# A change to a kernel

A Trainium2 kernel in raw Bass. Each change is traced through the code before it is run; then its result is given, and at the end why.

## The inputs

From the reference program:

~~~python
kernel_name = 'mk_decoder_postln_d4_seqx_r8_5be4a2'
~~~

The reference program's inputs, by name, type and shape:

~~~text
x: float32 [4, 256, 128]
ctx_1024: float32 [4, 512, 128]
mask_BxS2_bf1: bool [4, 512]
L0_attn_mask: int32 [1, 1, 256, 256]
L0_attn_w_kvc: float32 [128, 128]
L0_attn_b_kvc: float32 [128]
L0_attn_w_kvu: float32 [128, 256]
L0_attn_b_kvu: float32 [256]
L0_attn_w_qc: float32 [128, 32]
L0_attn_b_qc: float32 [32]
L0_attn_w_qu: float32 [32, 128]
L0_attn_b_qu: float32 [128]
L0_attn_w_o: float32 [128, 128]
L0_attn_b_o: float32 [128]
L0_xattn_g_x: float32 [128]
L0_xattn_b_x: float32 [128]
L0_xattn_g_l: float32 [128]
L0_xattn_b_l: float32 [128]
L0_xattn_w_q: float32 [128, 512]
L0_xattn_w_kv: float32 [128, 1024]
L0_xattn_w_out: float32 [512, 128]
L0_xattn_g_o: float32 [128]
L0_xattn_b_o: float32 [128]
L0_ffn_Wg: float32 [128, 8]
L0_ffn_bg: float32 [8]
L0_ffn_We: float32 [8, 128, 128]
L0_ffn_be: float32 [8, 128]
L1_attn_Wq: float32 [128, 128]
L1_attn_Wk: float32 [128, 128]
L1_attn_Wv: float32 [128, 128]
L1_attn_Wo: float32 [128, 128]
L1_attn_lambda_q1: float32 [4]
L1_attn_lambda_k1: float32 [4]
L1_attn_lambda_q2: float32 [4]
L1_attn_lambda_k2: float32 [4]
L1_attn_subln_g: float32 [8]
L1_xattn_Wq_w: float32 [128, 128]
L1_xattn_Wq_b: float32 [128]
L1_xattn_Wk_w: float32 [128, 128]
L1_xattn_Wk_b: float32 [128]
L1_xattn_Wv_w: float32 [128, 128]
L1_xattn_Wv_b: float32 [128]
L1_ffn_Wqkv: float32 [6, 128, 3072]
L1_ffn_q_scale: float32 [6, 64]
L1_ffn_k_scale: float32 [6, 64]
L1_ffn_Wo: float32 [6, 1024, 128]
L1_ffn_ln_g: float32 [6, 128]
L1_ffn_ln_b: float32 [6, 128]
L1_ffn_W1: float32 [6, 128, 682]
L1_ffn_b1: float32 [6, 682]
L1_ffn_W2: float32 [6, 341, 128]
L1_ffn_b2: float32 [6, 128]
L2_attn_Wq: float32 [128, 128]
L2_attn_bq: float32 [128]
L2_attn_Wk: float32 [128, 128]
L2_attn_bk: float32 [128]
L2_attn_Wv: float32 [128, 128]
L2_attn_bv: float32 [128]
L2_attn_Wp: float32 [8, 8]
L2_xattn_w_cq: float32 [128]
L2_xattn_b_cq: float32 []
L2_xattn_w_c: float32 [128]
L2_xattn_b_c: float32 []
L2_xattn_w_q: float32 [128]
L2_xattn_b_q: float32 []
L2_xattn_W_l: float32 [128, 512]
L2_xattn_b_l: float32 [128]
L2_ffn_Wg: float32 [128, 8]
L2_ffn_bg: float32 [8]
L2_ffn_W1: float32 [8, 128, 512]
L2_ffn_b1: float32 [8, 512]
L2_ffn_W2: float32 [8, 512, 128]
L2_ffn_b2: float32 [8, 128]
L3_attn_Wq: float32 [128, 128]
L3_attn_bq: float32 [128]
L3_attn_Wk: float32 [128, 128]
L3_attn_bk: float32 [128]
L3_attn_Wv: float32 [128, 128]
L3_attn_bv: float32 [128]
L3_attn_Wp: float32 [128, 128]
L3_attn_bp: float32 [128]
L3_xattn_Wv: float32 [128, 128]
L3_xattn_Wk: float32 [128, 128]
L3_xattn_Wq: float32 [128, 128]
L3_xattn_Wo: float32 [128, 128]
L3_xattn_bo: float32 [128]
L3_ffn_ln_g: float32 [128]
L3_ffn_ln_b: float32 [128]
L3_ffn_Wr: float32 [128, 7]
L3_ffn_W1: float32 [7, 128, 512]
L3_ffn_W3: float32 [7, 128, 512]
L3_ffn_W2: float32 [7, 512, 128]
L3_ffn_W1s: float32 [128, 512]
L3_ffn_W3s: float32 [128, 512]
L3_ffn_W2s: float32 [512, 128]
~~~

## The kernel

This version passes the check below. Parts that the changes do not touch are left out, as marked.

~~~python
from contextlib import ExitStack
import numpy as np
import concourse.bass as bass
from concourse import mybir
F32 = mybir.dt.float32
BF16 = mybir.dt.bfloat16
I32 = mybir.dt.int32
U32 = mybir.dt.uint32
U8 = mybir.dt.uint8
ALU = mybir.AluOpType
ACT = mybir.ActivationFunctionType
AX = mybir.AxisListType
P = 128
D = 128
B = 4
S = 256
# ... lines 17 to 31 left out
    def done(self, name, turn=0):
        return self.sem, turn * len(self.names) + self.place[name]
# ... lines 34 to 39 left out
    chip.lasting[name] = Steps(of.sem, names, of.begun + of.turn) if of else Steps(chip.stay.enter_context(chip.nc.semaphore(name)), names)
# ... lines 41 to 55 left out
def tail_dve(nc, eng, chip, t, dve, pool, turn, addend, residual, seq=None, of=""):
# ... lines 57 to 72 left out
def tail_pool(nc, eng, chip, t, dve, pool, turn, of=""):
# ... lines 74 to 85 left out
        self.before, self.by = self.value, by
# ... lines 87 to 104 left out
    def done(self, name):
        return self.count.of(self.place[name])
def counted(chip, name, by=1):
    if name not in chip.counts:
        chip.counts[name] = Count(chip.stay.enter_context(chip.nc.semaphore(name)))
# ... lines 110 to 113 left out
MISC = 7
class Strips:
    def __init__(self, nc, chip, ctx, label, NH, NK, turn_at=None):
# ... lines 117 to 153 left out
    def pair(self, b, g, u):
        return (b * self.G + g) * self.U + u
    def bank(self, b, g, u, i):
        return (2 * self.pair(b, g, u) + i) % 3
# ... lines 158 to 190 left out
    nc.gpsimd.memset(h.q[:, :, PAIR:B, :], 0.0).then_inc(*h.padded_q.one())
def strips_pad_keys(nc, chip, h, i):
    n = PAIR * h.NK // 512
    for x in range(n):
# ... lines 195 to 201 stand in the diff
        n = 2 * h.pair(b, g, u) + i
        if i == 0 and u == 0 and g == 0:
            eng.wait_ge(*h.heads_in[b].of(0))
        if n >= 3:
            eng.wait_ge(*h.maxed.of(n - 3))
    def scoresT_free(t, u, i):
        b, g = h.group(t)
        n = 2 * h.pair(b, g, u) + i
# ... lines 210 to 213 left out
    def masks(slot, u):
        if h.here(slot):
            for i in range(2):
                scores_free(slot, u, i)
                nc.tensor.matmul(ps[:, h.bank(*h.group(slot), u, i), :], chip.ident_b[:, :],
                                 mask[0].rearrange("p t k -> p (t k)"), start=True, stop=False)
        if h.here(slot - LAG):
            for i in range(2):
                scoresT_free(slot - LAG, u, i)
                nc.tensor.matmul(ps[:, 3 + h.bank(*h.group(slot - LAG), u, i), :], chip.ident_b[:, :], mask[1].rearrange("p t k -> p (t k)"), start=True, stop=False)
    def scores(t, u, i, p):
        (b, g), (j, _, s0) = h.group(t), h.quad(u)
        s, bank = s0 + i, h.bank(b, g, u, i)
        if p == 0 and mask is None:
# ... lines 228 to 230 left out
        out = nc.tensor.matmul(ps[:, bank, p * S:(p + 1) * S], h.q[strip, g, b, qt * P:(qt + 1) * P], h.k[strip, g, b, key:key + S],
                               start=mask is None, stop=mask is None or p == 1, tile_position=(STRIP * s, 0))
        if p == 1:
            out.then_inc(*h.scored.one())
# ... lines 235 to 240 stand in the diff
        strip = slice(STRIP * s, STRIP * s + STRIP)
        out = nc.tensor.matmul(ps[:, 3 + h.bank(b, g, u, i), p * S:(p + 1) * S], h.k[strip, g, b, kt * P:(kt + 1) * P], h.q[strip, g, b, :],
                               start=mask is None, stop=mask is None or p == 1, tile_position=(STRIP * s, 0))
        if p == 1:
            out.then_inc(*h.scoredT.one())
    def values(t, kt):
        b, g = h.group(t)
        if kt == 0:
            eng.wait_ge(*h.exped.of(2 * h.pair(b, g, h.last) + 1))
            if g == 0 and b % PAIR == 0:
                eng.wait_ge(*v_ready(b // PAIR))
            if t:
                eng.wait_ge(*h.copied.of(t - 1))
        for s in range(STRIPS):
            at = STRIP * s
            last = nc.tensor.matmul(ps[at:at + STRIP, 6, 0:S], h.v[:, b, kt, vhead(STRIPS * g + s), :],
# ... lines 257 to 260 left out
    def shift(b, m):
        eng.wait_ge(*h.maxed.of(2 * h.pair(b, 2 * m + 1, h.last) + 1))
        for qt in range(QT):
            last = nc.tensor.transpose(ps[0:2 * STRIPS, MISC, qt * P:(qt + 1) * P], h.nm[:, b, m, qt, :], chip.ident[:, :])
        last.then_inc(*h.turned.one())
    def heads(b, m):
        eng.wait_ge(*h.copied.of(b * h.G + 2 * m + 1))
        for g in range(2):
            for qt in range(QT):
                at = qt * S + g * P
                last = nc.tensor.transpose(ps[:, MISC, at:at + P], h.oT[:, b % 2, 2 * m + g, qt * P:(qt + 1) * P], chip.ident[:, :])
# ... lines 272 to 275 left out
    for slot in range(h.slots):
        for u in range(h.U):
            if mask is not None:
                masks(slot, u)
            elif slot < LAG:
                for i in range(2):
                    scores_free(slot, u, i)
                    nc.tensor.matmul(ps[:, h.bank(*h.group(slot), u, i), :], chip.ident_b[:, :],
                                     chip.ident_b[:, :].unsqueeze(1).to_broadcast([P, 4, P]), start=True, stop=True)
# ... lines 285 to 292 left out
            if (slot, u) in h.misc:
# ... lines 294 to 298 left out
                shift(b, m) if kind == "shift" else heads(b, m) if kind == "heads" else late(kind, b)
            if early is not None:
                early(slot, u)
def strips_act(nc, eng, chip, h, attT=None):
    ps = chip.ps
    for slot in range(h.slots):
        for u in range(h.U):
            t = slot - LAG
            if h.here(t):
                (b, g), (j, s0, _) = h.group(t), h.quad(u)
                for i in range(2):
                    n = 2 * h.pair(b, g, u) + i
# ... lines 311 to 321 left out
            if h.misc.get((slot, u), ("", 0, 0))[0] == "turn":
                b = h.misc[slot, u][1]
                eng.wait_ge(*h.crossed.of(b))
                nc.scalar.activation(attT[:, b % 2, :], ps[:, MISC, 0:S], ACT.Copy).then_inc(*h.uncrossed.one())
def strips_dve(nc, eng, chip, h, c, heads_of, addend, late=None):
    ps = chip.ps
    def maxima(t, u):
        (b, g), (j, _, s0) = h.group(t), h.quad(u)
        for i in range(2):
            bank = h.bank(b, g, u, i)
            eng.wait_ge(*h.scored.of(2 * h.pair(b, g, u) + i))
# ... lines 333 to 338 left out
    def shift(b, m):
# ... lines 340 to 343 left out
        nc.vector.tensor_copy(h.shift[:, n % 2, :], ps[0:2 * STRIPS, MISC, 0:S]).then_inc(*h.shifted.one())
    def heads(b, m):
        eng.wait_ge(*h.headed.of(b * h.GP + m))
        o = ps[:, MISC, :].rearrange("p (t h c) -> p t h c", t=QT, c=STRIP)
# ... lines 348 to 376 left out
    for slot in range(h.slots):
        for u in range(h.U):
# ... lines 379 to 387 left out
            if late is not None:
                late(slot, u)
# ... lines 390 to 401 left out
def strips_turn(nc, eng, chip, h, b, att):
    for qt in range(QT):
        last = nc.tensor.transpose(chip.ps[:, MISC, qt * P:(qt + 1) * P], att[:, qt, :], chip.ident[:, :])
    last.then_inc(*h.crossed.one())
def strips_out(nc, eng, chip, h, b, attT, wo, bo):
    eng.wait_ge(*h.uncrossed.of(b))
    for qt in range(QT):
        out = chip.ps[:, MISC, qt * P:(qt + 1) * P]
        last = nc.tensor.matmul(out, attT[:, b % 2, qt * P:(qt + 1) * P], wo, start=True, stop=bo is None)
        if bo is not None:
            last = nc.tensor.matmul(out, chip.ones[0:1, 0:P], bo, start=False, stop=True)
    last.then_inc(*h.projected.one())
def turn_tokens(nc, chip, bank, i):
# ... lines 415 to 420 stand in the diff
    "L1_attn_Wq": (P, D), "L1_attn_Wk": (P, D), "L1_attn_Wv": (P, D), "L1_attn_Wo": (P, D),
    "L2_attn_Wq": (P, D), "L2_attn_Wk": (P, D), "L2_attn_Wv": (P, D),
    "L2_ffn_Wg": (P, 8), "L2_ffn_b2": (8, D),
    "L3_attn_Wq": (P, D), "L3_attn_Wk": (P, D), "L3_attn_Wv": (P, D), "L3_attn_Wp": (P, D),
# ... lines 425 to 460 left out
def context_stage(nc, chip):
    with ExitStack() as ctx:
# ... lines 463 to 480 left out
        def _(eng):
            nc.vector.tensor_copy(fp(chip.ident_b), fp(chip.ident))
# ... lines 483 to 487 left out
def l0_attn(nc, chip):
    with ExitStack() as ctx:
# ... lines 490 to 500 left out
        ps, w = chip.ps, chip.w
# ... lines 502 to 504 left out
        dve = stepped(chip, "first_dve", ["mask", "maskb", "xT0", "cols", "scaled", "bv", "maskT", "low0", "k0", "v0", "v1"])
# ... lines 506 to 549 left out
        def _(eng):
            nc.vector.tensor_scalar(fp(mf), w["L0_attn_mask"], 0, MASKED, ALU.is_equal, ALU.mult).then_inc(*dve.end("mask"))
            eng.wait_ge(*dve.done("mask"))
# ... lines 553 to 575 left out
            def late(slot, u):
# ... lines 577 to 579 left out
            strips_dve(nc, eng, chip, h, c, heads_of, lambda b: ps[:, MISC, 0:S].rearrange("p (t d) -> p t d", t=QT), late)
        @block.tensor
        def _(eng):
# ... lines 583 to 592 left out
            def k(i, bank):
                nc.tensor.matmul(ps[:, bank, :], fp(wk), latent[:, i, :], start=True, stop=True).then_inc(*pe.end(f"k{i}"))
            def v(i, bank):
                for x in range(PAIR * QT):
                    last = nc.tensor.matmul(ps[:, bank, x * P:(x + 1) * P], latent[:, i, x * P:(x + 1) * P], wv, start=True, stop=True)
# ... lines 598 to 603 stand in the diff
            nc.tensor.matmul(ps[0:32, 6, 3:4], w["L0_attn_b_qc"], one, start=True, stop=True).then_inc(*pe.end("cols"))
            eng.wait_ge(*dve.done("mask"))
            for kt in range(QT):
                for qt in range(QT):
                    last = nc.tensor.transpose(ps[:, 2 + kt, qt * P:(qt + 1) * P], mf[:, qt, kt * P:(kt + 1) * P], chip.ident[:, :])
            last.then_inc(*pe.end("maskT"))
            eng.wait_ge(*dve.done("xT0"))
            latents(0)
            eng.wait_ge(*dve.done("low0"))
            q(0, 0)
            eng.wait_ge(*act.done("latent0"))
# ... lines 615 to 620 stand in the diff
                    eng.wait_ge(*act.done("xT1"))
                    latents(1)
                if (slot, u) == (1, 0):
                    eng.wait_ge(*act.done("low1"))
                    q(1, 4)
# ... lines 626 to 629 left out
                    eng.wait_ge(*act.done("k1"))
                    eng.wait_ge(*dve.done("v1"))
            def late(kind, b):
                if kind == "turn":
                    strips_turn(nc, eng, chip, h, b, heads_of(b).rearrange("p t h c -> p t (h c)"))
# ... lines 635 to 640 stand in the diff
        h = Strips(nc, chip, ctx, "l3x", 16, S2, turn_at=16 // STRIPS + 6)
        c = Closing(nc, chip, ctx, "l3x", h)
        xT = sb("xT", [P, B // PAIR, PAIR * S])
        q1, k1 = sb("q1", [P, B // PAIR, PAIR * S]), sb("k1", [P, B // PAIR, PAIR * S2])
        wq, wk = sb("wq", [P, D]), sb("wk", [P, D])
        att, attT = sb("att", [P, 2, QT, 16, 8]), sb("attT", [P, 2, S])
        ps, w = chip.ps, chip.w
# ... lines 648 to 683 left out
        def _(eng):
# ... lines 685 to 693 left out
            def late(slot, u):
# ... lines 695 to 700 left out
            strips_dve(nc, eng, chip, h, c, heads_of, lambda b: ps[:, MISC, 0:S].rearrange("p (t d) -> p t d", t=QT), late)
        @block.tensor
        def _(eng):
# ... lines 704 to 712 left out
            k(0, 5)
            k(1, 6)
            eng.wait_ge(*dve.done("xT0"))
            nc.tensor.matmul(ps[:, 7, :], fp(wq), xT[:, 0, :], start=True, stop=True).then_inc(*pe.end("q0"))
# ... lines 717 to 722 stand in the diff
                if (slot, u) == (0, 0):
                    eng.wait_ge(*act.done("xT1"))
                    nc.tensor.matmul(ps[:, 5, :], fp(wq), xT[:, 1, :], start=True, stop=True).then_inc(*pe.end("q1"))
                if (slot, u) == (0, 2):
# ... lines 727 to 736 left out
                    eng.wait_ge(*dve.done("v3"))
            def late(kind, b):
                if kind == "turn":
                    strips_turn(nc, eng, chip, h, b, heads_of(b).rearrange("p t h c -> p t (h c)"))
# ... lines 741 to 746 stand in the diff
        h = Strips(nc, chip, ctx, "l2a", 16, S)
        c = Closing(nc, chip, ctx, "l2a", h)
        pairs, N = range(B // PAIR), PAIR * S
        block_diag, bv = sb("block_diag", [P, STRIPS, h.hd, h.G]), sb("bv", [P, 16, 8])
# ... lines 751 to 753 left out
        ps, w = chip.ps, chip.w
# ... lines 755 to 790 left out
        def _(eng):
# ... lines 792 to 811 left out
            def late(slot, u):
# ... lines 813 to 815 left out
            strips_dve(nc, eng, chip, h, c, heads_of, lambda b: heads_of(b).rearrange("p t h c -> p t (h c)"), late)
        @block.tensor
        def _(eng):
# ... lines 819 to 827 left out
            nc.tensor.matmul(ps[:, 7, 0:D], chip.ones[0:1, 0:P], w["L2_attn_bv"], start=True, stop=True).then_inc(*pe.end("bv"))
            eng.wait_ge(*act.done("q0_0"))
            nc.tensor.matmul(ps[:, 0, :], mixed, q0[:, 0, :], start=True, stop=True).then_inc(*pe.end("q1_0"))
            eng.wait_ge(*dve.done("k0_0"))
# ... lines 832 to 837 stand in the diff
                    eng.wait_ge(*act.done("xT1"))
                    nc.tensor.matmul(ps[:, 5, :], w["L2_attn_Wq"], xT[:, 1, :], start=True, stop=True).then_inc(*pe.end("q0_1"))
                    nc.tensor.matmul(ps[:, 6, :], w["L2_attn_Wk"], xT[:, 1, :], start=True, stop=True).then_inc(*pe.end("k0_1"))
                if (slot, u) == (1, 0):
                    eng.wait_ge(*act.done("q0_1"))
                    nc.tensor.matmul(ps[:, 4, :], mixed, q0[:, 1, :], start=True, stop=True).then_inc(*pe.end("q1_1"))
                    eng.wait_ge(*act.done("k0_1"))
                    nc.tensor.matmul(ps[:, 5, :], mixed, k0[:, 1, :], start=True, stop=True).then_inc(*pe.end("k1_1"))
                if (slot, u) == (1, 1):
                    v(1, 6)
# ... lines 848 to 854 stand in the diff
        sb = lambda n, s, dt=F32: ctx.enter_context(nc.sbuf_tensor(f"l1a_{n}", s, dt))
        G = 32 // STRIPS
        h = Strips(nc, chip, ctx, "l1a", 32, S, turn_at=G + 8)
        c = Closing(nc, chip, ctx, "l1a", h)
# ... lines 859 to 869 left out
        ps, w = chip.ps, chip.w
# ... lines 871 to 911 left out
        def _(eng):
# ... lines 913 to 938 left out
            def late(slot, u):
# ... lines 940 to 945 left out
                for b in range(B):
                    at = (slot - b * h.G - h.G, u)
                    if at == (5, 1):
# ... lines 949 to 951 left out
                        pair = heads_of(b).rearrange("p t (h two) c -> p (t h) two c", two=2)
                        nc.vector.scalar_tensor_tensor(fp(diff).rearrange("p t h c -> p (t h) c"), pair[:, :, 1, :], neglam[:, 0:1],
                                                       pair[:, :, 0, :], ALU.mult, ALU.add).then_inc(*diffs.one())
# ... lines 955 to 969 left out
            strips_dve(nc, eng, chip, h, c, heads_of, lambda b: ps[:, MISC, 0:S].rearrange("p (t d) -> p t d", t=QT), late)
        @block.tensor
        def _(eng):
            def project(i, m, banks):
                for n, name in enumerate(("qk"[m], "qk"[m] + "swap")):
                    nc.tensor.matmul(ps[:, banks[n], :], weights[:, m, n, :], xT[:, i, :], start=True, stop=True).then_inc(*pe.end(f"{name}{i}"))
            def v(i, bank):
                for x in range(PAIR * QT):
# ... lines 978 to 983 stand in the diff
            eng.wait_ge(*pool.done("k"))
# ... lines 985 to 990 stand in the diff
                    eng.wait_ge(*act.done("xT1"))
                    project(1, 0, (5, 6))
                if (slot, u) == (0, 1):
                    project(1, 1, (7, 4))
                if (slot, u) == (1, 1):
                    eng.wait_ge(*dve.done("qsin1"))
                    v(1, 6)
                if (slot, u) == (2, 0):
                    eng.wait_ge(*dve.done("ksin1"))
                if (slot, u) == (LAG - 1, 1):
# ... lines 1001 to 1011 stand in the diff
    for i in range(PAIR):
        eng.wait_ge(*ready(i))
        nc.vector.tensor_tensor(fp(t[i].y), addend(i), residual(i), ALU.add).then_inc(*dve.end(f"sum{i}"))
    for i in range(PAIR):
# ... lines 1016 to 1038 left out
def l3_attn(nc, chip):
    with ExitStack() as ctx:
# ... lines 1041 to 1043 left out
        pe_s, dve_s, act_s, pool_s, _ = stage_sems(nc, ctx, "l3a")
# ... lines 1045 to 1048 left out
        ps, w = chip.ps, chip.w
        both = lambda *names: [f"{n}{i}" for i in range(PAIRS) for n in names]
# ... lines 1051 to 1056 left out
        bank = {"q0": 0, "q1": 1, "k0": 2, "k1": 3, "v0": 4, "v1": 5, "kv0": 6, "kv1": 7, "oT0": 0, "oT1": 1, "y0": 2, "y1": 3}
# ... lines 1058 to 1141 left out
        def _(eng):
# ... lines 1143 to 1180 left out
            inputs(0)
            inputs(1)
            products(0)
            attended(0)
            products(1)
# ... lines 1186 to 1191 stand in the diff
        self.n, self.tiles = n, tiles
        self.m, self.eq, self.best = sb("m", [P, tiles]), sb("eq", [P, tiles, n]), sb("best", [P, tiles])
def pick_steps(p):
    return [p + s for s in ("max", "eq", "cand", "best", "pick")]
def pick_first(nc, eng, chip, k, dve, b, p, v, out):
# ... lines 1197 to 1226 left out
def l0_ffn(nc, chip):
    E, TILES, AHEAD = 8, B * QT, 3
    with ExitStack() as ctx:
        sb = lambda n, s: ctx.enter_context(nc.sbuf_tensor(f"l0f_{n}", s, F32))
        pe_s, dve_s, act_s, pool_s, _ = stage_sems(nc, ctx, "l0f")
# ... lines 1232 to 1237 left out
        ps, w = chip.ps, chip.w
# ... lines 1239 to 1255 left out
        both = lambda n: ps[:, 2 * (n % AHEAD):2 * (n % AHEAD) + 2, :]
# ... lines 1257 to 1335 left out
        def _(eng):
# ... lines 1337 to 1375 left out
            for n in range(TILES):
                mixed(n)
                if n + AHEAD < TILES:
                    experts(n + AHEAD)
# ... lines 1380 to 1385 stand in the diff
        pe_s, dve_s, act_s, pool_s, _ = stage_sems(nc, ctx, "l1x")
        xT, qT, rest = sb("xT", [P, B, S]), sb("qT", [P, B, S]), sb("rest", [P, B, QT, D])
        kT, v = sb("kT", [P, B, S2]), sb("v", [P, B, CT, D])
        nm, den, rden = sb("nm", [P, B, QT]), sb("den", [P, B, QT]), sb("rden", [P, B, QT])
        pr, prT = sb("pr", [P, 2, QT, S2]), sb("prT", [P, 2, QT, CT, P])
        y, stats, mv, rstd = sb("y", [P, 2, QT, D]), sb("stats", [P, B, QT, 6]), sb("mv", [P, B, QT, 2]), sb("rstd", [P, B, QT])
        ps, w = chip.ps, chip.w
# ... lines 1393 to 1401 left out
        pair = lambda b: 2 * (b % 2)
# ... lines 1403 to 1415 left out
        def _(eng):
# ... lines 1417 to 1422 left out
            def weights(b):
# ... lines 1424 to 1426 left out
                for qt in range(QT):
                    last = nc.scalar.activation(pr[:, b % 2, qt, :], ps[:, pair(b) + qt, :], ACT.Exp, bias=nm[:, b, qt:qt + 1],
                                                accum_out=den[:, b, qt:qt + 1])
                last.then_inc(*act.end(f"exp{b}"))
            def turned(b):
# ... lines 1432 to 1434 left out
                nc.scalar.activation(prT[:, b % 2, 0, :, :].rearrange("p t q -> p (t q)"), ps[:, pair(b), :], ACT.Copy).then_inc(*act.end(f"c{b}"))
# ... lines 1436 to 1452 left out
        def _(eng):
# ... lines 1454 to 1460 left out
            def maxima(b):
                eng.wait_ge(*pe.done(f"s{b}"))
                nc.vector.tensor_reduce(nm[:, b, :], ps[:, pair(b):pair(b) + 2, :], AX.X, ALU.max, negate=True).then_inc(*dve.end(f"nm{b}"))
            def turned(b):
# ... lines 1465 to 1469 left out
                nc.vector.tensor_copy(prT[:, b % 2, 1, :, :].rearrange("p t q -> p (t q)"), ps[:, pair(b) + 1, :]).then_inc(*dve.end(f"c{b}"))
# ... lines 1471 to 1518 left out
        def _(eng):
# ... lines 1520 to 1542 left out
            def scores(b):
# ... lines 1544 to 1550 left out
                for qt in range(QT):
                    last = nc.tensor.matmul(ps[:, pair(b) + qt, :], qT[:, b, qt * P:(qt + 1) * P], kT[:, b, :], start=True, stop=True)
                last.then_inc(*pe.end(f"s{b}"))
            def turned(b):
                eng.wait_ge(*act.done(f"exp{b}"))
                for qt in range(QT):
                    for kt in range(CT):
                        last = nc.tensor.transpose(ps[:, pair(b) + qt, kt * P:(kt + 1) * P], pr[:, b % 2, qt, kt * P:(kt + 1) * P], chip.ident[:, :])
# ... lines 1559 to 1584 left out
            scores(2)
            outputs(0)
            scores(3)
            outputs(1)
            turned(2)
# ... lines 1590 to 1595 stand in the diff
        pe_s, dve_s, act_s, pool_s, _ = stage_sems(nc, ctx, "l2x")
        xT, xw, rest = sb("xT", [P, B, S]), sb("xw", [P, B, S]), sb("rest", [P, B, QT, D])
        bsum, nm, den, rden, top = sb("bsum", [P, 1]), sb("nm", [P, B, QT]), sb("den", [P, B, QT]), sb("rden", [P, B, QT]), sb("top", [P, B, QT])
        pr, prT = sb("pr", [P, 2, QT, S2]), sb("prT", [P, 2, QT, CT, P])
        att, xatt = sb("att", [P, 2, S]), sb("xatt", [P, 2, S])
# ... lines 1601 to 1603 left out
        ps, w = chip.ps, chip.w
# ... lines 1605 to 1618 left out
        pair = lambda b: 2 * (b % 2)
# ... lines 1620 to 1636 left out
        def _(eng):
# ... lines 1638 to 1642 left out
            def weights(b):
# ... lines 1644 to 1646 left out
                for qt in range(QT):
                    last = nc.scalar.activation(pr[:, b % 2, qt, :], ps[:, pair(b) + qt, :], ACT.Exp, bias=nm[:, b, qt:qt + 1],
# ... lines 1649 to 1653 left out
            def turned(b):
# ... lines 1655 to 1657 left out
                nc.scalar.activation(prT[:, b % 2, 0, :, :].rearrange("p t q -> p (t q)"), ps[:, pair(b), :], ACT.Copy).then_inc(*act.end(f"c{b}"))
# ... lines 1659 to 1682 left out
        def _(eng):
# ... lines 1684 to 1689 left out
            def scored(b):
                eng.wait_ge(*pe.done(f"s{b}"))
                nc.vector.tensor_reduce(nm[:, b, :], ps[:, pair(b):pair(b) + 2, :], AX.X, ALU.max, negate=True).then_inc(*dve.end(f"nm{b}"))
# ... lines 1693 to 1708 left out
            def turned(b):
# ... lines 1710 to 1712 left out
                nc.vector.tensor_copy(prT[:, b % 2, 1, :, :].rearrange("p t q -> p (t q)"), ps[:, pair(b) + 1, :]).then_inc(*dve.end(f"c{b}"))
# ... lines 1714 to 1785 left out
        def _(eng):
# ... lines 1787 to 1790 left out
            def scores(b):
# ... lines 1792 to 1795 left out
                for qt in range(QT):
                    nc.tensor.matmul(ps[:, pair(b) + qt, :], xw[:, b, qt * P:(qt + 1) * P], chip.ctxT[:, b, :], start=True, stop=True)
# ... lines 1798 to 1804 left out
                last.then_inc(*pe.end(f"s{b}"))
            def row(b):
                eng.wait_ge(*dve.done(f"top{b}"))
                for qt in range(QT):
# ... lines 1809 to 1814 stand in the diff
                        last = nc.tensor.transpose(ps[:, pair(b) + qt, kt * P:(kt + 1) * P], pr[:, b % 2, qt, kt * P:(kt + 1) * P], chip.ident[:, :])
                last.then_inc(*pe.end(f"t{b}"))
            def to_all(b):
                eng.wait_ge(*dve.done(f"rowmax{b}"))
# ... lines 1819 to 1870 left out
            to_all(3)
            sums(2)
            attended(2)
            sums(3)
# ... lines 1875 to 1880 stand in the diff
    ITEMS, N = PAIRS * QT, B * PAIRS * QT
    with ExitStack() as ctx:
        sb = lambda n, s, dt=F32: ctx.enter_context(nc.sbuf_tensor(f"l0x_{n}", s, dt))
        sem = lambda n: ctx.enter_context(nc.semaphore(f"l0x_{n}"))
# ... lines 1885 to 1891 left out
        mask_u8, mask, first_row = sb("mask_u8", [1, B, S2], U8), sb("mask", [P, B, S2], BF16), sb("first_row", [P, P], BF16)
# ... lines 1893 to 1895 left out
        ps, w = chip.ps, chip.w
# ... lines 1897 to 1924 left out
        def _(eng):
            nc.gpsimd.memset(fp(first_row), 0.0)
            nc.gpsimd.memset(fp(mask), 0.0).then_inc(masks, 1)
# ... lines 1928 to 1957 left out
        def _(eng):
# ... lines 1959 to 2050 left out
            nc.vector.tensor_scalar(mask[0:1, :, :], fp(mask_u8), 0, MASKED, ALU.is_equal, ALU.mult).then_inc(rows_set, 1)
# ... lines 2052 to 2088 left out
        def _(eng):
# ... lines 2090 to 2109 left out
            for n in range(N + 1):
                b, i = n // ITEMS, n % ITEMS
                names = [k for k in (INPUTS[i] if b + 1 < B else []) if k[0] == "v"]
                early = names[:1] if len(names) > 1 else []
                for name in early:
# ... lines 2115 to 2119 left out
                for name in names[len(early):]:
                    values(name, b + 1)
        @block.tensor
        def _(eng):
# ... lines 2124 to 2157 left out
            def scores(n):
# ... lines 2159 to 2167 left out
                for bank in (at, at + 2):
                    nc.tensor.matmul(ps[:, bank, :], first_row[:, :], mask[:, b, :], start=True, stop=False)
# ... lines 2170 to 2199 left out
            def out_product(b):
# ... lines 2201 to 2204 left out
                    eng.wait_ge(*val_s.done(f"v{KT - 1}_{b + 1}"))
                else:
                    eng.wait_ge(*close_s.done(f"y_{b - 1}"))
                for q in range(QT):
                    for c in range(PAIRS):
# ... lines 2210 to 2215 stand in the diff
                b, i = n // ITEMS, n % ITEMS
                names = INPUTS[i] if b < B else []
                if n < N:
                    scores(n)
                for at in range(4):
# ... lines 2221 to 2223 left out
                        values(n - 2)
                    name = names[at] if at < len(names) else None
                    if name == "y":
                        if b:
                            out_product(b - 1)
# ... lines 2229 to 2234 stand in the diff
    n = w1.shape[0]
    rows = [w1, w2.reshape(n, -1, P, D).transpose(0, 2, 1, 3).reshape(n, P, -1), b1.reshape(n, -1, P).transpose(0, 2, 1)]
    return np.ascontiguousarray(np.concatenate(rows, axis=2).reshape(n * P, -1))
def l2_ffn(nc, chip):
    E, F, T, TILES, N, RING = 8, 512, B * S, B * QT, L2_TILES, 6
    C = F // P
    ROW = 2 * F + C
    with ExitStack() as ctx:
# ... lines 2243 to 2259 left out
        ps, w = chip.ps, chip.w
# ... lines 2261 to 2290 left out
        def _(eng):
# ... lines 2292 to 2313 left out
            for pair in range(B // PAIR):
                tails_pool(nc, eng, chip, t[PAIR * pair:], dve, pool, pair)
        @block.vector
        def _(eng):
# ... lines 2318 to 2378 left out
            for pair in range(B // PAIR):
                tails_dve(nc, eng, chip, t[PAIR * pair:], dve, pool, pair, lambda i: gathered[PAIR * pair + i].of(QT - 1),
                          lambda i: of(back, PAIR * pair + i), lambda i: of(kept, PAIR * pair + i))
# ... lines 2382 to 2405 left out
        def _(eng):
# ... lines 2407 to 2445 left out
            def outer(j):
# ... lines 2447 to 2450 left out
                eng.wait_ge(*rdve.done(f"r{j}"))
                if g >= 2 and j % 4 == 0:
                    eng.wait_ge(*ydve.done(f"y{g - 2}"))
                for c in range(C):
# ... lines 2455 to 2460 stand in the diff
                    inner(j)
                if j:
                    outer(j - 1)
                if j % 4 == 2 and j // 4 + 1 < len(L2_GROUPS):
                    turn(j // 4 + 1)
# ... lines 2466 to 2471 stand in the diff
    E, F, T, TILES = 7, 512, B * S, B * QT
    C, K, N = F // P, L3_SLOTS // P, L3_SLOTS
    with ExitStack() as ctx:
        sb = lambda n, s, dt=F32: ctx.enter_context(nc.sbuf_tensor(f"l3f_{n}", s, dt))
# ... lines 2476 to 2494 left out
        ps, w = chip.ps, chip.w
# ... lines 2496 to 2505 left out
        cdve = stepped(chip, "first_dve", [f"{s}0" for s in places] + [f"{s}1" for s in places[:5] + ["based"] + places[5:]] + ["weight"])
# ... lines 2507 to 2547 left out
        def _(eng):
# ... lines 2549 to 2554 left out
            for i in range(2 * TILES):
                if i % TILES == 0:
                    eng.wait_ge(*cdve.done(f"sent{i // TILES}"))
# ... lines 2558 to 2565 left out
            early, late = slice(0, TILES - QT), slice(TILES - QT, TILES)
            for part, which in ((early, ""), (late, "_last")):
# ... lines 2568 to 2572 left out
        def _(eng):
# ... lines 2574 to 2607 left out
            def placed(s):
# ... lines 2609 to 2614 left out
                nc.vector.tensor_copy(a0[:, n + 1:2 * n + 1, :], ps[:, bank, S:S + n * E].rearrange("p (i e) -> p i e", e=E)).then_inc(*cdve.end(f"run{s}"))
                for src, dst, step, before, name in ((a0, a1, 1, "run", "two"), (a1, a0, 2, "two", "four"), (a0, a1, 4, "four", "eight")):
                    eng.wait_ge(*cdve.done(f"{before}{s}"))
                    nc.vector.tensor_tensor(dst[:, n:2 * n + 1, :], src[:, n:2 * n + 1, :], src[:, n - step:2 * n + 1 - step, :], ALU.add)\
                        .then_inc(*cdve.end(f"{name}{s}"))
                eng.wait_ge(*cdve.done(f"eight{s}"))
                nc.vector.tensor_tensor(offs[:, at, :], ps[:, bank, 0:n * E].rearrange("p (i e) -> p i e", e=E), a1[:, n:2 * n, :], ALU.add)\
                    .then_inc(*cdve.end(f"pos{s}"))
                eng.wait_ge(*cdve.done(f"pos{s}"))
                if s:
                    nc.vector.tensor_tensor(offs[:, at, :], offs[:, at, :], run[:, 1, 0, 2 * n:2 * n + 1, :].to_broadcast([P, n, E]), ALU.add)\
                        .then_inc(*cdve.end("based1"))
                    eng.wait_ge(*cdve.done("based1"))
                nc.vector.scalar_tensor_tensor(keep[:, at, :], offs[:, at, :], float(L3_CAPACITY), picks[:, at, :], ALU.is_lt, ALU.mult)\
                    .then_inc(*cdve.end(f"keep{s}"))
                eng.wait_ge(*cdve.done(f"keep{s}"))
                nc.vector.scalar_tensor_tensor(offs[:, at, :], offs[:, at, :], float(L3_CAPACITY - 1), w["c_slots"][:, 0:E].unsqueeze(1)
                                               .to_broadcast([P, n, E]), ALU.min, ALU.add).then_inc(*cdve.end(f"row{s}"))
                eng.wait_ge(*cdve.done(f"row{s}"))
                nc.vector.tensor_tensor(offs[:, at, :], offs[:, at, :], picks[:, at, :], ALU.mult).then_inc(*cdve.end(f"mine{s}"))
                eng.wait_ge(*cdve.done(f"mine{s}"))
                nc.vector.tensor_reduce(slot[:, at], offs[:, at, :], AX.X, ALU.add).then_inc(*cdve.end(f"slot{s}"))
                nc.vector.tensor_reduce(kept[:, at], keep[:, at, :], AX.X, ALU.add).then_inc(*cdve.end(f"kept{s}"))
                eng.wait_ge(*cdve.done(f"slot{s}"))
                nc.vector.tensor_copy(home[:, at], slot[:, at]).then_inc(*cdve.end(f"home{s}"))
                eng.wait_ge(*cdve.done(f"kept{s}"))
                nc.vector.scalar_tensor_tensor(away[:, at], slot[:, at], w["c_slots"][:, E:E + 1], kept[:, at], ALU.subtract, ALU.mult)\
                    .then_inc(*cdve.end(f"away{s}"))
                eng.wait_ge(*cdve.done(f"away{s}"))
                nc.vector.tensor_scalar(sent[:, at], away[:, at], w["c_slots"][:, E:E + 1], None, ALU.add).then_inc(*cdve.end(f"sent{s}"))
# ... lines 2645 to 2656 left out
            nc.vector.tensor_tensor(fp(weight), fp(kept), fp(gates).rearrange("p s t -> p (s t)"), ALU.mult).then_inc(*cdve.end("weight"))
# ... lines 2658 to 2660 left out
            eng.wait_ge(*cdve.done("weight"))
# ... lines 2662 to 2713 left out
        def _(eng):
# ... lines 2715 to 2735 left out
            def turn(r):
                eng.wait_ge(*loaded[r].of(3))
                if r == 1:
                    eng.wait_ge(*cdve.done("pos1"))
# ... lines 2740 to 2762 left out
            def rows(r, i):
                if i == 0:
                    eng.wait_ge(*mdve.done(f"mid{first(r) + C - 1}"))
                if r == 1:
                    eng.wait_ge(*cdve.done("pos0"))
                elif i == 0:
                    eng.wait_ge(*yact.done(f"y{r - 1}"))
                for c in range(C):
                    last = nc.tensor.matmul(ps[:, 5, i * D:(i + 1) * D], midx[:, r % 2, c, i * P:(i + 1) * P], w2[:, r, c, :],
                                            start=c == 0, stop=c == C - 1)
# ... lines 2773 to 2778 stand in the diff
                    outer(g - 2)
                if r > 1 and c:
                    rows(r - 1, c - 1)
                if 0 < r < E and c == 2:
# ... lines 2783 to 2821 left out
def l1_ffn_enter(nc, chip, f):
    with ExitStack() as ctx:
# ... lines 2824 to 2832 left out
        a, ps = chip.a, chip.ps
# ... lines 2834 to 2846 left out
            sp.wait_ge(loads, n)
        @block.tensor
        def _(eng):
            for b in range(B):
# ... lines 2851 to 2856 stand in the diff
            last.then_inc(*pe.end("cols"))
        @block.vector
        def _(eng):
            nc.vector.memset(fp(f.mean_w), 1.0 / D)
# ... lines 2861 to 2869 left out
def l1_ffn_leave(nc, chip, f):
    with ExitStack() as ctx:
# ... lines 2872 to 2887 left out
                tail_dve(nc, eng, chip, t, dve, pool, b, chip.ps[:, b, 0:S].rearrange("p (t d) -> p t d", t=QT), fp(xb))
        @block.tensor
        def _(eng):
            for b in range(B):
# ... lines 2892 to 2897 stand in the diff
    def __init__(self, t):
        self.t, self.layer, self.b, self.odd = t, t // B, t % B, t % 2
        self.real = 0 <= t < B * FFN_LAYERS
    def past(self, n):
# ... lines 2902 to 2908 left out
TURNS = [(n // 2 % 2, n // 4 * 4 + n % 2 * 2, n // 2 * 2) for n in range(8)]
# ... lines 2910 to 2921 left out
def fed(chip, name, n=P):
    bank, half = FED[name]
# ... lines 2924 to 2939 left out
        w.both = sb("both", [P, 2 * ITEMS, 2, S])
# ... lines 2941 to 2949 left out
        w.S, w.T, w.V = lasting(chip, "scores", each("S", ITEMS)), lasting(chip, "turned", each("T", ITEMS)), lasting(chip, "values", each("V", ITEMS))
# ... lines 2951 to 3055 left out
    ps = chip.ps
# ... lines 3057 to 3135 left out
def l1_ffn_act(nc, eng, chip, f, w):
    DH, ps = FFN_DH, chip.ps
# ... lines 3138 to 3142 left out
    def turned(x, n):
        to_k, pair, _ = TURNS[n]
        after(eng, w.turn, f"t{n}", x)
        dst = w.kT[:, x.odd, pair:pair + 2, EDGE:EDGE + S] if to_k else w.qT[:, x.odd, pair:pair + 2, :]
# ... lines 3147 to 3191 left out
        after(eng, w.norm, "diff", x)
        after(eng, w.feed, "y2", x.past(1))
        nc.scalar.activation(w.g[:, 2, :], fp(w.diff), ACT.Square).then_inc(*w.moved.end("dsq"))
    l1_ffn_run(eng, ACT_PLAN, {"q": PROJECT, "e": PROJECT, "v": PROJECT, "xs": 2, "shift": FEED, "dsq": FEED, "gelu": FEED, "tab": PROJECT, "xn": FEED},
               {"q": square, "e": turned, "v": values, "X": weights, "c": kept, "gelu": gelu, "xs": next_input, "shift": residual_moved, "dsq": squares,
# ... lines 3197 to 3202 stand in the diff
        if q == 0:
            eng.wait_ge(w.qk_in[u // 2], x.layer * 16 + 16)
        if u == 0:
            after(eng, w.xsteps, "xs", x)
        after(eng, w.rot, f"rot{(u - 2) % QK}", x.past(0 if u >= 2 else 1))
# ... lines 3208 to 3223 left out
    def turn(x, n):
        _, pair, even = TURNS[n]
        after(eng, w.unit_norm, f"qk{even + 1}", x)
        before = {0: "v8", 2: "v9", 3: "v10", 4: "v11"}
# ... lines 3228 to 3255 left out
    def band(x, c):
# ... lines 3257 to 3259 left out
        for j in range(2):
            nc.tensor.matmul(ps[:, SCORE_BANK + j, 0:QT * SEEN], chip.ident_b[:, :], fp(f.band).rearrange("p q t -> p (q t)"), start=True, stop=False)
# ... lines 3262 to 3279 left out
        before = x if c >= BEHIND else x.past(1)
# ... lines 3281 to 3369 left out
    before = (np.arange(P)[:, None] < np.arange(P)[None, :]).astype(f)
# ... lines 3371 to 3375 left out
def program(nc, a, out, stages):
    with ExitStack() as ctx:
        sb = lambda n, s, dt=F32: ctx.enter_context(nc.sbuf_tensor(n, s, dt))
        chip = Chip()
        chip.out = out
        chip.a, chip.nc, chip.stay, chip.counts, chip.lasting = a, nc, ctx, {}, {}
        chip.ps = ctx.enter_context(nc.psum_tensor("ps", [P, 8, 512], F32))
        chip.x_tok = sb("x_tok", [P, B, QT, D])
        chip.ctx_tok = sb("ctx_tok", [P, B, CT, D])
        chip.ctxT = sb("ctxT", [P, B, S2])
        chip.ident, chip.ident_b = sb("ident", [P, P]), sb("ident_b", [P, P], BF16)
        chip.ones = sb("ones", [P, 512])
        chip.neghalf, chip.eps = sb("neghalf", [P, S]), sb("eps", [P, 8])
        chip.zeros = sb("zeros", [P, P])
        chip.scratch = sb("scratch", [P, 8])
        chip.w = {}
        chip.initial_loads = [
            (fp(chip.ident), a["c_ident"]),
            (fp(chip.x_tok), a["x"].rearrange("b (t p) d -> p b t d", p=P)),
            (fp(chip.ctx_tok), a["ctx_1024"].rearrange("b (t p) d -> p b t d", p=P)),
        ]
        chip.turned_weights, chip.later_loads = [], []
# ... lines 3398 to 3444 left out
        chip.later_loaded = ctx.enter_context(nc.semaphore("later_loaded"))
# ... lines 3446 to 3472 left out
~~~

## The check

Each version is built for the chip and then run in the instruction-level simulator with its race detector on. The run must end, and the outputs must be finite and agree with the reference within bounds. A version can fail by a data race, a semaphore race, a deadlock, NaN or inf, wrong values, a read of memory that it has not written, or a refusal by the build. The simulator fills memory that was never written with NaN and refuses most reads of bytes that still belong to an earlier tile.

## Change 1, to the kernel above

~~~diff
--- before.py
+++ after.py
@@ -195,7 +195,7 @@
         keys = h.k[:, :, PAIR * i:PAIR * i + PAIR, :].rearrange("p g b n -> p g (b n)")[:, :, 512 * x:512 * (x + 1)]
         last = nc.scalar.activation(keys, fp(chip.ones).unsqueeze(1).to_broadcast([P, h.G, 512]), ACT.Copy)
     last.then_inc(*h.padded_k.one())
-def strips_pe(nc, eng, chip, h, vhead, v_ready, mask=None, early=None, late=None):
+def strips_pe(nc, eng, chip, h, vhead, v_ready, mask=None, early=None, late=None, ahead=0):
     ps = chip.ps
     def scores_free(t, u, i):
         b, g = h.group(t)
@@ -235,6 +235,8 @@
     def scoresT(t, u, i, p):
         (b, g), (j, s0, _) = h.group(t), h.quad(u)
         s = s0 + i
+        if (t, u, i, p) == (0, 0, 0, 0):
+            stay_busy(nc, chip, 3 + h.bank(b, g, u, i), ahead)
         if p == 0 and mask is None:
             scoresT_free(t, u, i)
         kt = 2 * j + p
@@ -415,6 +417,9 @@
     for x in range(PAIR * QT):
         last = nc.tensor.transpose(chip.ps[:, bank, x * P:(x + 1) * P], chip.x_tok[:, PAIR * i + x // QT, x % QT, :], chip.ident[:, :])
     return last
+def stay_busy(nc, chip, bank, n):
+    for _ in range(n):
+        nc.tensor.matmul(chip.ps[:, bank, :], chip.ident_b[:, :], chip.ident_b[:, :].unsqueeze(1).to_broadcast([P, 4, P]), start=True, stop=True)
 LOADS = {
     "L0_attn_w_kvc": (P, D), "L0_attn_w_kvu": (P, 2 * D), "L0_attn_w_qc": (P, 32), "L0_attn_w_qu": (32, D),
     "L0_attn_w_o": (P, D), "L0_xattn_w_q": (P, 512), "L0_xattn_w_kv": (P, 1024), "L0_ffn_Wg": (P, 8), "L0_ffn_be": (8, D),
@@ -598,6 +603,7 @@
                 last.then_inc(*pe.end(f"v{i}"))
             turn_tokens(nc, chip, 4, 0).then_inc(*pe.end("xT0"))
             nc.tensor.matmul(ps[:, 7, 0:D], chip.ones[0:1, 0:P], bkv[:, D:2 * D], start=True, stop=True)
+            stay_busy(nc, chip, 0, 18)
             eng.wait_ge(*pool.done("wk"))
             for n, row in enumerate((rows[:, 0, :], rows[:, 1, :], w["L0_attn_b_kvc"])):
                 nc.tensor.matmul(ps[:, 6, n:n + 1], row, one, start=True, stop=True)
@@ -615,6 +621,7 @@
             k(0, 1)
             v(0, 2)
             turn_tokens(nc, chip, 4, 1).then_inc(*pe.end("xT1"))
+            stay_busy(nc, chip, 5, 24)
             eng.wait_ge(*dve.done("v0"))
             def early(slot, u):
                 if (slot, u) == (0, 0):
@@ -635,6 +642,7 @@
                 else:
                     strips_out(nc, eng, chip, h, b, attT, w["L0_attn_w_o"], w["L0_attn_b_o"])
             strips_pe(nc, eng, chip, h, lambda i: i, lambda i: dve.done(f"v{i}"), mask=(mq, mk), early=early, late=late)
+            stay_busy(nc, chip, 0, 8)
 def l3_xattn(nc, chip):
     with ExitStack() as ctx:
         sb = lambda n, s, dt=F32: ctx.enter_context(nc.sbuf_tensor(f"l3x_{n}", s, dt))
@@ -717,6 +725,7 @@
             v(0, 2)
             v(1, 3)
             turn_tokens(nc, chip, 4, 1).then_inc(*pe.end("xT1"))
+            stay_busy(nc, chip, 1, 28)
             eng.wait_ge(*act.done("q0"))
             eng.wait_ge(*dve.done("v1"))
             def early(slot, u):
@@ -741,6 +750,7 @@
                 else:
                     strips_out(nc, eng, chip, h, b, attT, w["L3_xattn_Wo"][:, 0, :], w["L3_xattn_bo"])
             strips_pe(nc, eng, chip, h, lambda i: i, lambda i: dve.done(f"v{PAIR * i + 1}"), early=early, late=late)
+            stay_busy(nc, chip, 0, 6)
 def l2_attn(nc, chip):
     with ExitStack() as ctx:
         sb = lambda n, s, dt=F32: ctx.enter_context(nc.sbuf_tensor(f"l2a_{n}", s, dt))
@@ -832,6 +842,7 @@
             nc.tensor.matmul(ps[:, 1, :], mixed, k0[:, 0, :], start=True, stop=True).then_inc(*pe.end("k1_0"))
             v(0, 2)
             turn_tokens(nc, chip, 4, 1).then_inc(*pe.end("xT1"))
+            stay_busy(nc, chip, 3, 24)
             eng.wait_ge(*dve.done("v0"))
             def early(slot, u):
                 if (slot, u) == (0, 0):
@@ -848,7 +859,8 @@
                 if (slot, u) == (LAG - 1, 1):
                     eng.wait_ge(*act.done("k1_1"))
                     eng.wait_ge(*dve.done("v1"))
-            strips_pe(nc, eng, chip, h, lambda i: i, lambda i: dve.done(f"v{i}"), early=early)
+            strips_pe(nc, eng, chip, h, lambda i: i, lambda i: dve.done(f"v{i}"), early=early, ahead=8)
+            stay_busy(nc, chip, 0, 9)
 LAMBDA_INIT = 0.8 - 0.6 * float(np.exp(-0.3 * 12))
 def l1_attn(nc, chip):
     with ExitStack() as ctx:
@@ -978,6 +990,7 @@
                     last = nc.tensor.matmul(ps[:, bank, x * P:(x + 1) * P], xT[:, i, x * P:(x + 1) * P], w["L1_attn_Wv"], start=True, stop=True)
                 last.then_inc(*pe.end(f"v{i}"))
             turn_tokens(nc, chip, 4, 0).then_inc(*pe.end("xT0"))
+            stay_busy(nc, chip, 7, 9)
             eng.wait_ge(*dve.done("xT0"))
             eng.wait_ge(*pool.done("q"))
             project(0, 0, (0, 1))
@@ -985,6 +998,7 @@
             project(0, 1, (2, 3))
             v(0, 5)
             turn_tokens(nc, chip, 4, 1).then_inc(*pe.end("xT1"))
+            stay_busy(nc, chip, 7, 37)
             eng.wait_ge(*dve.done("v0"))
             def early(slot, u):
                 if (slot, u) == (0, 0):
@@ -1001,11 +1015,13 @@
                     eng.wait_ge(*dve.done("v1"))
             def late(kind, b):
                 if kind == "turn":
+                    stay_busy(nc, chip, MISC, 5 if b < B - 1 else 32)
                     eng.wait_ge(*gains.of(b))
                     strips_turn(nc, eng, chip, h, b, fp(gained).rearrange("p t h c -> p t (h c)"))
                 else:
                     strips_out(nc, eng, chip, h, b, attT, w["L1_attn_Wo"], None)
             strips_pe(nc, eng, chip, h, lambda i: i // 2, lambda i: dve.done(f"v{i}"), early=early, late=late)
+            stay_busy(nc, chip, 0, 7)
 def paired(names):
     return [f"{n}{i}" for n in names for i in range(PAIR)]
 def tails_dve(nc, eng, chip, t, dve, pool, turn, ready, addend, residual):
@@ -1186,6 +1202,7 @@
             projected(0)
             attended(1)
             projected(1)
+            stay_busy(nc, chip, 0, 13)
 class Pick:
     def __init__(self, nc, ctx, label, n, tiles=QT):
         sb = lambda k, s: ctx.enter_context(nc.sbuf_tensor(f"{label}_{k}", s, F32))
@@ -1380,6 +1397,7 @@
                 if n == 0:
                     eng.wait_ge(*act.done("gateT0"))
                     turned_gates(1)
+            stay_busy(nc, chip, 5, 6)
 def l1_xattn(nc, chip):
     with ExitStack() as ctx:
         sb = lambda n, s: ctx.enter_context(nc.sbuf_tensor(f"l1x_{n}", s, F32))
@@ -1590,6 +1608,7 @@
             turned(3)
             outputs(2)
             outputs(3)
+            stay_busy(nc, chip, 6, 12)
 def l2_xattn(nc, chip):
     with ExitStack() as ctx:
         sb = lambda n, s: ctx.enter_context(nc.sbuf_tensor(f"l2x_{n}", s, F32))
@@ -1809,6 +1828,7 @@
                     last = nc.tensor.transpose(small(b)[0:1, qt * P:(qt + 1) * P], top[:, b, qt:qt + 1], chip.ident[:, :])
                 last.then_inc(*pe.end(f"row{b}"))
             def turned(b):
+                stay_busy(nc, chip, pair(b), 5)
                 eng.wait_ge(*dve.done(f"norm{b}"))
                 for qt in range(QT):
                     for kt in range(CT):
@@ -1875,6 +1895,7 @@
             joined(2)
             attended(3)
             joined(3)
+            stay_busy(nc, chip, 0, 6)
 def l0_xattn(nc, chip):
     H, DH, NK = 8, 64, S2 + S
     KT, PAIRS = NK // P, H // 2
@@ -2210,6 +2231,7 @@
                         last = nc.tensor.matmul(ps[:, 7, q * P:(q + 1) * P], attT[:, b % 2, c, q * P:(q + 1) * P], w["L0_xattn_w_out"][:, c, :],
                                                 start=(c == 0), stop=(c == PAIRS - 1))
                 last.then_inc(*pe_y.end(f"y{b}"))
+            stay_busy(nc, chip, 7, 19)
             for name in A0:
                 inputs(name, 0)
             for n in range(N + 2):
@@ -2229,6 +2251,7 @@
                     elif name and b + 1 < B:
                         inputs(name, b + 1)
             out_product(B - 1)
+            stay_busy(nc, chip, 0, 24)
 L2_TILES = B * S // P + 8 - 1
 L2_GROUPS = [range(at, min(at + 4, L2_TILES)) for at in range(0, L2_TILES, 4)]
 def l2_ffn_rows(w1, w2, b1):
@@ -2455,6 +2478,7 @@
                     last = nc.tensor.matmul(ps[:, 5 + g % 2, j % 4 * D:(j % 4 + 1) * D], hT[:, j % 2, c * P:(c + 1) * P],
                                             wr[:, j % RING, F + c * D:F + (c + 1) * D], start=c == 0, stop=c == C - 1)
                 last.then_inc(*mpe.end(f"y{j}"))
+            stay_busy(nc, chip, 0, 95)
             turn(0)
             for j in range(N + 1):
                 if j < N:
@@ -2466,6 +2490,7 @@
             for q in range(TILES):
                 last = nc.tensor.matmul(ps[:, q // 4, q % 4 * D:(q % 4 + 1) * D], oneT[:, q * P:(q + 1) * P], w["L2_ffn_b2"], start=True, stop=True)
             last.then_inc(*gpe.end("b2"))
+            stay_busy(nc, chip, 2, 80)
 L3_CAPACITY = -(-5 * B * S * 2 // (4 * 7))
 L3_SLOTS = -(-L3_CAPACITY // P) * P
 def l3_ffn(nc, chip):
@@ -2773,6 +2798,8 @@
                 last.then_inc(*mpe.end(f"y{r}_{i}"))
             for g, (r, c, half) in enumerate(work):
                 if g == first(1):
+                    eng.wait_ge(*cdve.done("pos1"))
+                    stay_busy(nc, chip, 4, 18)
                     turn(1)
                 inner(g)
                 if 2 <= g < first(1) + 2:
@@ -2851,6 +2878,7 @@
                 for q in range(QT):
                     last = nc.tensor.transpose(ps[:, b, q * P:(q + 1) * P], chip.x_tok[:, b, q, :], chip.ident[:, :])
                 last.then_inc(*pe.end(f"x{b}"))
+            stay_busy(nc, chip, 5, 14)
             eng.wait_ge(loads, 8 * 16)
             for i, src, n in vectors:
                 last = nc.tensor.transpose(ps[0:n, 4, 8 * i:8 * i + FFN_LAYERS], src, chip.ident[0:FFN_LAYERS, 0:FFN_LAYERS])
@@ -2892,6 +2920,7 @@
                 for q in range(QT):
                     last = nc.tensor.transpose(chip.ps[:, b, q * P:(q + 1) * P], f.xr[:, b, q * P:(q + 1) * P], chip.ident[:, :])
                 last.then_inc(*pe.end("y"))
+            stay_busy(nc, chip, 5, 44)
 class FfnWork:
     pass
 class Unit:
@@ -3197,6 +3226,7 @@
                 "tab": tables, "xn": normed})
 def l1_ffn_pe(nc, eng, chip, f, w):
     H, DH, ps = FFN_HEADS, FFN_DH, chip.ps
+    stay_busy(nc, chip, 0, 9)
     eng.wait_ge(w.ready, 2)
     def projected(x, u):
         k, hh, q = PROJ[u]
~~~

### Trace

1. Hunks in order.
- `strips_pe` gains `ahead=0`. `scoresT` at (0,0,0,0) calls `stay_busy` on bank 3 + bank(0,0,0,0).
- `stay_busy` is new: n matmuls of `ident_b` by a broadcast `ident_b` into one whole bank, start and stop set, no semaphore.
- l0_attn: bank 0 ×18, bank 5 ×24, bank 0 ×8 at the end.
- l3_xattn: bank 1 ×28, bank 0 ×6.
- l2_attn: bank 3 ×24, `ahead=8`, bank 0 ×9.
- l1_attn: bank 7 ×9, bank 7 ×37, MISC ×5 or ×32 before the `gains` wait, bank 0 ×7.
- l3_attn: bank 0 ×13. l0_ffn: bank 5 ×6. l1_xattn: bank 6 ×12.
- l2_xattn: bank `pair(b)` ×5 before the `norm{b}` wait, bank 0 ×6.
- l0_xattn: bank 7 ×19, bank 0 ×24. l2_ffn: bank 0 ×95, bank 2 ×80.
- l3_ffn: an added wait on `pos1`, bank 4 ×18.
- l1_ffn: bank 5 ×14 on entering, bank 5 ×44 on leaving, bank 0 ×9 in `l1_ffn_pe`.

2. Operand legality. `ident_b` is [128,128] BF16, and the moving operand is a [P,4,P] broadcast, 512 columns. The output is one 512-word fp32 bank, exactly 2 KiB, which the Trainium skill's PSUM page allows for one matmul. The same expression already stands in the `slot < LAG` filler. `ident_b` is written in `context_stage` by `nc.vector.tensor_copy(fp(chip.ident_b), fp(chip.ident))`, a stage before `l0_attn`. No new memory is allocated.

3. General hazard. A filler destroys its bank and clears its bits, so it needs three things: no live data, no open accumulation, and no other engine still reading that bank. For these fillers, which take all 128 rows, PE against PE is in program order, since the PSUM page says matmul writes land in issue order. The question per site is therefore whether a wait already passed on PE covers the bank's last ACT or DVE reader.

4. l0_attn. First site: bank 4 has xT0 and bank 7 has the bias row. Bank 0 has no printed use until `q(0, 0)`, which rewrites it. Second site: banks 0, 1, 2 and 4 hold q0, k0, v0 and xT1, and 6 and 7 held `cols` and the bias. Bank 5 is not among them. If `latents(0)` used it, `eng.wait_ge(*act.done("latent0"))` came before. The body of `latents` is left out.

5. End of `strips_pe`, bank 0 in four stages. Score banks are `(2 * pair + i) % 3`, read by the maxima on DVE. PE waits in `shift`: `h.maxed.of(2 * h.pair(b, 2 * m + 1, h.last) + 1)`. For b=3 and the last m, that is the final score count. Banks 3 to 5 are the transposed scores and 6 the values, so bank 0 has no reader left. This closes for all four.

6. l3_xattn, bank 1. Printed uses are 5, 6, 7, 2, 3 and 4, and bank 1 stays empty until score n=1. l1_attn, bank 7: the printed PE order is xT0 in 4, project to 0 and 1, project to 2 and 3, v in 5, xT1 in 4. Bank 7 first receives `project(1, 1, (7, 4))` at (0,1), after both fillers. Clean.

7. l2_attn, bank 3. Printed uses: q1_0 in 0, k1_0 in 1, v in 2, xT1 in 4, bv in 7; later 5, 6, then 4, 5, then 6. Lines 819-827 are left out, so bank 3's earlier use is not visible. With `ahead=8`, the bank is 3 + 0 = 3 before the first transposed score. `mask` is None there, so no mask product has opened bank 3, and no exp has read it yet. The following score matmul has start set. No accumulation is harmed.

8. l1_attn `late("turn")`. The fillers write MISC before `gains.of(b)`. Could DVE still be reading heads or a shift from MISC? `gains` would have covered the heads read, and it now comes later. In l0_attn and l3_xattn, however, the turn branch calls `strips_turn` at once, and `strips_turn` has no wait. It writes MISC and reads the merged heads. Both orders must then come from `strips_pe` between `if (slot, u) in h.misc:` and the dispatch, lines 294-298, which are left out but common to every stage. The call is in the same place for l1_attn, so the fillers inherit that MISC guard. They read only `ident_b`, so they need nothing from `gained`. The 32 at b=3 only last longer, with no one else due in MISC until `crossed`.

9. l3_attn. oT0 has bank 0, y0 bank 2 and y1 bank 3. `projected(0)` consumes the moved copy of oT0, so the reader of bank 0 must be past. After `projected(1)` only 2 and 3 are live. l0_ffn: `both(n)` is banks 2·(n%3) and the next, so bank 5 was last used by tile 5. Tiles 6 and 7 occupy 0-3. `mixed(6)` and `mixed(7)` have run before the filler; their waits are left out, though a wait for tile 7's product on an in-order consumer covers tile 5.

10. l1_xattn, bank 6. Scores and turned weights take 0-3. The output banks lie in left-out lines, so whether `outputs(2)` or `outputs(3)` uses bank 6 cannot be told. This stays open.

11. l2_xattn `turned(b)`. Bank `pair(b)` holds scores read by DVE (`nm`) and by the Exp on ACT. `norm{b}` follows Exp, so a filler before that wait needs another proof that Exp has finished. `row(b)` waits for `top{b}`. `top` is a per-query value, and if it comes from `den`, Exp is past. Its producer and the call order are left out. For b=2, the bank is 0, shared with b=0, whose copy was waited for by `scores(2)`. This is the riskiest site. The data itself is rewritten by the transposes afterwards.

12. l2_xattn end, bank 0: b=2's turned copy, long consumed by `attended(2)`. l0_xattn: bank 7 is filled before any input. At the end, values for the last item have waited for its kept weights on ACT, an in-order consumer, so the earlier reads of score bank 0 are past.

13. l2_ffn. Bank 0 before `turn(0)`: the gate work is in left-out lines. `b2` later writes banks 0 and 1 (q//4) with start set, and the final filler uses bank 2, outside 0, 1 and the outer banks 5 and 6. The last `outer` waited for `r{j}`, so its inner bank is read out.

14. l3_ffn. Does the new `pos1` wait deadlock? `turn(1)` waits for `loaded[1]`, then for `pos1`, with no PE work between, so the set of prerequisites is the same. `pos1` is the last DVE reader of its placement bank, and `pos0` guards bank 5 in `rows`. Bank 4 for the other half agrees with this guard.

15. l1_ffn. On entering: x is in banks 0-3 and the vectors in 4, so 5 is free. On leaving: 0-3 are used, 5 is free. `l1_ffn_pe` fills bank 0 at its start, after the enter stage. The later `band` matmuls write it anew, with start set.

16. Weighing. No printed line shows a live bank overwritten or a reader left unordered. Open are bank 6 in l1_xattn, the Exp reader in l2_xattn and the gate banks in l2_ffn; a fault there would be a race. The riskiest access with printed support is the MISC filler, closed by `strips_turn` needing the same guard in l0_attn. The forecast is a pass, with a data race as the alternative.

Verdict before the run: it passes the check (chance of passing: 75 in 100).

### Result

The version failed with a data race.

~~~text
PsumBankConflict: PSUM bank conflict (core 0): PE WRITE(ps) and the earlier Activation READ(ps) both use PSUM bank 0, partitions 0-31, and nothing orders them: the earlier instruction is Activation instruction #2240 and engine PE is only synchronized with Activation instructions through #2239.
Prior Instruction I-28884 : ACT Activation wait:S[l2x_dve_steps]>=3 out=[dt.float32@l2x_pr_set:[[2048, 128], [1, 512]], dt.float32@l2x_den_set:[[8, 128], [1, 1]]] in=[dt.float32@ps_set:[[4096, 128], [1, 512]], dt.float32@l2x_nm_set:[[8, 128], [1, 1]], 1, 0] func=ActivationFunctionType.Exp 
Current Instruction I-29108 :  PE Matmult out=[dt.float32@ps_set:[[4096, 128], [1, 512]]] in=[dt.bfloat16@ident_b_set:[[128, 128], [0, 4], [1, 128]], dt.bfloat16@ident_b_set:[[128, 128], [1, 128]]] start_tensor_calc=True stop_tensor_calc=True tile_size=(128, 128) tile_position=(0, 0) 
~~~

## Trying a fix

Step 11 found it. PE's unordered write is the filler in `turned(b)`; Activation #2240 is the `l2x` Exp reading bank 0, and PE is ordered only through #2239. `norm{b}` already guards the transposes into that bank, so the filler needs that same wait first.

~~~diff
--- before.py
+++ after.py
@@ -1829,6 +1829,6 @@
                 last.then_inc(*pe.end(f"row{b}"))
             def turned(b):
+                eng.wait_ge(*dve.done(f"norm{b}"))
                 stay_busy(nc, chip, pair(b), 5)
-                eng.wait_ge(*dve.done(f"norm{b}"))
                 for qt in range(QT):
                     for kt in range(CT):
~~~

The first transposes of `turned(b)` wrote bank `pair(b)` right after the `norm{b}` wait in the passing kernel, so fillers at that point meet no reader left unordered, and the transposes then rewrite the data. No wait or count is added, so no deadlock is brought in. The remaining risk is a second fault that the first one hid, in a stage after `l2x` such as `l2_ffn`, whose gate banks are left out. Chance of passing: 86 in 100.

The patched version passed the check.

The run confirms that the five fillers are safe behind `norm{b}`, and no later stage failed; the patched version was not run on a chip. The lines that place `norm{b}` after Exp are left out; that the wait covers this read rests on the passing kernel and on this run. The fault is cured with the full count kept, but the fillers are now issued only after the wait for `norm{b}`, so they no longer fill that wait, and the order is stronger than this read needs. A wait on Exp's own step, of the kind that l1_xattn has in `eng.wait_ge(*act.done(f"exp{b}"))`, would also order the filler after this read; l2_xattn's step name is left out, and that form was not run.

## Why change 1 failed

Two engines may not use one PSUM bank in the same 32-partition quadrant unless something orders them. The message applies that rule, and the Trainium skill's page "PSUM — Partial Sum Buffer" agrees: such accesses at the same time raise `PSUM_COLLISION`, and reads can return wrong data. Before the change, the wait on `norm{b}` stood ahead of PE's first write in `turned(b)`. A chip would be harmed when the accesses overlap, or when a filler overwrites the scores before Exp has read them.

The trace in hindsight. Step 11 reached the right place and wrote the right test: a filler before the `norm{b}` wait "needs another proof that Exp has finished". It then supplied a supposition, that `top` might come from `den`, and left the site unresolved. The printed `row(b)` wait names only `top{b}`. The sibling stage shows what is needed: in l1_xattn, PE's `turned(b)` begins with `eng.wait_ge(*act.done(f"exp{b}"))` before writing `pair(b)`.

Its last remark, that the transposes rewrite the data afterwards, is true but does not bear on the fault. Exp reads the scores before those transposes, so the later rewrite does not protect that read.

Step 16 still lists the Exp reader among the open sites and says that a fault there would be a race, yet it forecasts a pass. It ranks the MISC filler first among the accesses "with printed support", so the site that step 11 had called the riskiest did not decide the forecast. Step 8 infers the MISC guard from other stages rather than from a printed wait; the patched version keeps that filler and passes.

To carry over. When an instruction that touches a PSUM bank is added, or moved above a wait that guards the bank, name the last accesses to that bank and quadrant by other engines and find what still orders each of them against it. If nothing does, count the site as a PSUM race. If the lines that would decide are left out, the site stays open and should lower the forecast.
